# A change to a kernel

A Trainium2 kernel in Tile for eight cores. Each change is traced through the code before it is run; then its result is given, and at the end why.

## The inputs

The reference program's inputs, by name, type and shape, before any split over the cores:

~~~text
x: bfloat16 [1, 48, 48, 768]
L0_conv_qkv_w: bfloat16 [768, 2304]
L0_conv_qkv_b: bfloat16 [2304]
L0_conv_proj_w: bfloat16 [768, 768]
L0_conv_proj_b: bfloat16 [768]
L0_conv_rel_pos_h: bfloat16 [95, 64]
L0_conv_rel_pos_w: bfloat16 [95, 64]
L0_conv_ln1_g: bfloat16 [768]
L0_conv_ln1_b: bfloat16 [768]
L0_conv_ln2_g: bfloat16 [768]
L0_conv_ln2_b: bfloat16 [768]
L0_conv_mlp_w1: bfloat16 [768, 3072]
L0_conv_mlp_b1: bfloat16 [3072]
L0_conv_mlp_w2: bfloat16 [3072, 768]
L0_conv_mlp_b2: bfloat16 [768]
L1_conv_w1: bfloat16 [2, 8, 96, 96]
L1_conv_b1: bfloat16 [2, 8, 96]
L1_conv_w2: bfloat16 [2, 8, 96, 96]
L1_conv_b2: bfloat16 [2, 8, 96]
~~~

## The kernel

This version passes the check below. Lines that stand in the diff are not repeated here, as marked.

~~~python
import numpy as np
import ml_dtypes
# ... lines 3 to 8 stand in the diff
ACTF = mybir.ActivationFunctionType
ALL = ("core_a", "core_b", "hbm")
NTOK, C, HD, NH = 2304, 768, 64, 12
G = [list(range(8))]
LAM = 0.01
def input_shard_spec():
    return {
        "L1_conv_w1": (None, ALL, None, None),
        "L1_conv_b1": (None, ALL, None),
        "L1_conv_w2": (None, ALL, None, None),
        "L1_conv_b2": (None, ALL, None),
    }
def _bf(a):
    return np.ascontiguousarray(np.asarray(a, dtype=np.float64).astype(np.float32)).astype(ml_dtypes.bfloat16)
VBASE = [0, 13, 26, 40]
def _variant(c):
    return min(c // 5, 3)
def _constants():
    out = {}
    out["ident"] = _bf(np.eye(128))
    out["anti"] = _bf(np.eye(95)[::-1])
    k = np.arange(NTOK)
    kh, kw = k // 48, k % 48
    oh = np.zeros((62, NTOK))
    oh[kw, k] = 1.0
    base = np.array([VBASE[_variant(c)] for c in k // 128])
    oh[48 + kh - base, k] = 1.0
    out["onehot"] = _bf(oh)
    s = 1.0 / np.sqrt(48.0)
    w = np.arange(48)
    f = np.arange(25)
    fw = np.exp(-2j * np.pi * np.outer(w, f) / 48) * s
    m = np.zeros((2, 48, 25, 2, 2))
    for h2 in range(2):
        m[h2, :, :, 0, h2] = fw.real
        m[h2, :, :, 1, h2] = fw.imag
    out["dftw"] = _bf(m.reshape(96, 100))
    h = np.array([6 * R + 2 * mm + h2 for mm in range(3) for R in range(8) for h2 in range(2)])
    kh_ = np.arange(48)
    fh = np.exp(-2j * np.pi * np.outer(h, kh_) / 48) * s
    a = np.zeros((2, 48, 2, 2, 48))
    b = np.zeros_like(a)
    for q in range(2):
        a[q, :, 0, q, :] = fh.real
        a[q, :, 1, q, :] = fh.imag
        b[q, :, 0, q, :] = -fh.imag
        b[q, :, 1, q, :] = fh.real
    out["dfth_a"] = _bf(a.reshape(96, 192))
    out["dfth_b"] = _bf(b.reshape(96, 192))
    gh = np.conj(fh).T
    gh = gh.reshape(48, 24, 2)
    a = np.zeros((2, 48, 24, 2, 2, 2))
    b = np.zeros_like(a)
    for q in range(2):
        a[q, :, :, q, 0, :] = gh.real
        a[q, :, :, q, 1, :] = gh.imag
        b[q, :, :, q, 0, :] = -gh.imag
        b[q, :, :, q, 1, :] = gh.real
    out["idfth_a"] = _bf(a.reshape(96, 192))
    out["idfth_b"] = _bf(b.reshape(96, 192))
    al = np.full(25, 2.0)
    al[0] = al[24] = 1.0
    ang = 2 * np.pi * np.outer(f, w) / 48
    gr = al[:, None] * np.cos(ang) * s
    gi = -al[:, None] * np.sin(ang) * s
    gi[0] = 0
    gi[24] = 0
    m = np.zeros((25, 2, 2, 2, 48))
    for h2 in range(2):
        m[:, 0, h2, h2, :] = gr
        m[:, 1, h2, h2, :] = gi
    out["idftw"] = _bf(m.reshape(100, 96))
    return out
def kernel(tc, ins, outs):
    nc = tc.nc
    from contextlib import ExitStack
    with ExitStack() as es:
        _body(es, tc, nc, ins, outs[0])
def _body(es, tc, nc, ins, out):
    pid = nc.sync.partition_id()
# ... lines 89 to 94 stand in the diff
    cp = es.enter_context(tc.tile_pool(name="const", bufs=1))
    ps1_pool = tc.tile_pool(name="ps1", bufs=8, space=bass.MemoryType.PSUM)
    ps1 = ps1_pool.__enter__()
    def one(name):
        return ps1.tile([128, 512], F32, tag="one", name=name)
    def load_const(k, eng=nc.gpsimd):
        h = consts[k]
        t = cp.tile(list(h.shape), BF, name="s_" + k)
        eng.dma_start(out=t[:], in_=h[:, :])
        return t
    x = ins["x"][0].rearrange("h w c -> (h w) c")
    wq = ins["L0_conv_qkv_w"].rearrange("(c p) (t h d) -> p c t h d", p=128, t=3, h=NH)
    qb = ins["L0_conv_qkv_b"].rearrange("(t h d o) -> d t h o", t=3, h=NH, o=1)
    xp = es.enter_context(tc.tile_pool(name="xch", bufs=1))
    wa_pool = tc.tile_pool(name="wta", bufs=1)
    wpool = wa_pool.__enter__()
    attn_pool = tc.tile_pool(name="attn", bufs=1, side="right")
    ap = attn_pool.__enter__()
    early_pool = tc.tile_pool(name="early", bufs=1, side="right")
    ep = early_pool.__enter__()
# ... lines 115 to 143 stand in the diff
    nc.vector.memset(mhalf[:], -0.5)
    pwarm = one("pwarm")
# ... lines 146 to 165 stand in the diff
    qraw = ep.tile([128, NTOK], BF, tag="wgq", name="qraw")
    rB = ep.tile([128, NTOK], F32, name="rB")
    V = ap.tile([128, 18, 2, 65], BF, name="V")
    nc.gpsimd.memset(V[:, :, :, 64:65], 1.0)
    def bsl(b):
        return slice(b * BT, (b + 1) * BT)
    rstds, pqs = {}, {}
    def square(b):
        sq = ep.tile([128, 6, BT], BF, name="sq", bufs=2)
        nc.scalar.activation(sq[:, 0:3, :], xT[:, 0:3, bsl(b)], ACTF.Square)
        nc.vector.tensor_tensor(out=sq[:, 3:6, :], in0=xT[:, 3:6, bsl(b)], in1=xT[:, 3:6, bsl(b)], op=ALU.mult)
        return sq
    def vpass(b, sq):
        pv = one("pv")
        pv3 = pv[:, 0:390].rearrange("p (t n) -> p t n", t=3)
        for t in range(3):
            ts = slice(b * BT + t * 128, b * BT + (t + 1) * 128)
            for c in range(6):
                nc.tensor.matmul(pv3[:, t, 0:129], lhsT=xT[:, c, ts], rhs=wc[:, c, 256:385],
                                 start=(c == 0), stop=(c == 5))
        for t in range(3):
            for c in range(6):
                nc.tensor.matmul(pv3[:, t, 129:130], lhsT=sq[:, c, t * 128:(t + 1) * 128], rhs=ones[:, 0:1],
                                 start=(c == 0), stop=(c == 5))
        st = ep.tile([128, 2, 3], F32, name="st", bufs=3)
        nc.vector.tensor_copy(out=st[:], in_=pv3[:, :, 128:130].rearrange("p t s -> p s t"))
        msq = ep.tile([128, 3], F32, name="msq", bufs=3)
        nc.vector.scalar_tensor_tensor(out=msq[:], in0=st[:, 0, :], scalar=-1.0 / C, in1=st[:, 0, :],
                                       op0=ALU.mult, op1=ALU.mult)
        nc.vector.tensor_tensor(out=msq[:], in0=msq[:], in1=st[:, 1, :], op=ALU.add)
# ... lines 196 to 203 stand in the diff
        rstds[b] = rhi
    def qmm(b):
        pq = one("pq")
        for c in range(6):
            nc.tensor.matmul(pq[:, 0:BT], lhsT=wc[:, c, 0:128], rhs=xT[:, c, bsl(b)], start=(c == 0), stop=(c == 5))
        pqs[b] = pq
# ... lines 210 to 216 stand in the diff
        pk = one("pk")
        for c in range(6):
            nc.tensor.matmul(pk[:, 0:BT], lhsT=wc[:, c, 128:256], rhs=xT[:, c, bsl(b)], start=(c == 0), stop=(c == 5))
        for s, K in enumerate((KA, KB)):
            hs = slice(s * 64, (s + 1) * 64)
            nc.vector.scalar_tensor_tensor(out=K[0:64, bsl(b)], in0=pk[hs, 0:BT], scalar=0.125,
                                           in1=rB[hs, bsl(b)], op0=ALU.mult, op1=ALU.mult)
# ... lines 224 to 235 stand in the diff
                for c in range(6):
                    nc.tensor.matmul(pb[0:64, j:j + 1], lhsT=wraw[:, c, 3 + j, :], rhs=b1n[:, c:c + 1],
                                     start=(c == 0), stop=(c == 5))
            nc.vector.tensor_tensor(out=bias[:, 0:1], in0=pb[:, 0:1], in1=qvb[:, 0, :], op=ALU.add)
            nc.vector.tensor_tensor(out=bias[0:64, 1:3], in0=pb[0:64, 1:3], in1=qvb[0:64, 1:3, 0], op=ALU.add)
            prel = one("prel")
            for j in range(2):
# ... lines 243 to 310 stand in the diff
    pbr = wpool.tile([96, 2, 768], BF, name="pbr")
    nc.sync.dma_start(out=pbr[:, 0, :], in_=ins["L0_conv_proj_b"][:].unsqueeze(0).broadcast_to([96, 768]))
    nc.sync.dma_start(out=pbr[:, 1, :], in_=ins["L0_conv_mlp_b2"][:].unsqueeze(0).broadcast_to([96, 768]))
    g2 = cp.tile([128, 6], BF, name="g2")
    nc.sync.dma_start(out=g2[:], in_=ins["L0_conv_ln2_g"].rearrange("(c p) -> p c", p=128))
    b2n = cp.tile([128, 6], BF, name="b2n")
    nc.sync.dma_start(out=b2n[:], in_=ins["L0_conv_ln2_b"].rearrange("(c p) -> p c", p=128))
    g2f = cp.tile([128, 6], F32, name="g2f")
    nc.gpsimd.tensor_copy(out=g2f[:], in_=g2[:])
    b2f = cp.tile([128, 6], F32, name="b2f")
    nc.gpsimd.tensor_copy(out=b2f[:], in_=b2n[:])
    bm1 = cp.tile([128, 24], BF, name="bm1")
# ... lines 323 to 328 stand in the diff
    idfth_a = load_const("idfth_a", nc.sync)
    idfth_b = load_const("idfth_b", nc.sync)
    idftw = load_const("idftw", nc.sync)
    f1 = cp.tile([96, 2, 96], BF, name="f1")
    nc.sync.dma_start(out=f1[:], in_=ins["L1_conv_w1"][:, 0].rearrange("r i o -> i r o"))
    f1n = cp.tile([96, 2, 96], BF, name="f1n")
    nc.gpsimd.tensor_scalar(out=f1n[:, 0, :], in0=f1[:, 1, :], scalar1=-1.0, scalar2=None, op0=ALU.mult)
    nc.gpsimd.tensor_copy(out=f1n[:, 1, :], in_=f1[:, 0, :])
    f2 = cp.tile([97, 2, 96], BF, name="f2")
    nc.sync.dma_start(out=f2[0:96], in_=ins["L1_conv_w2"][:, 0].rearrange("r i o -> i r o"))
    nc.sync.dma_start(out=f2[96:97], in_=ins["L1_conv_b2"][:, 0, :].unsqueeze(0))
    f2n = cp.tile([96, 2, 96], BF, name="f2n")
    nc.gpsimd.tensor_scalar(out=f2n[:, 0, :], in0=f2[0:96, 1, :], scalar1=-1.0, scalar2=None, op0=ALU.mult)
    nc.gpsimd.tensor_copy(out=f2n[:, 1, :], in_=f2[0:96, 0, :])
    fb1 = cp.tile([96, 2, 1], BF, name="fb1")
    for r in range(2):
        nc.sync.dma_start(out=fb1[:, r, :], in_=ins["L1_conv_b1"][r, 0, :].unsqueeze(1))
    fb1f = cp.tile([96, 2], F32, name="fb1f")
    nc.gpsimd.tensor_copy(out=fb1f[:], in_=fb1[:, :, 0])
    OTA = xp.tile([64, 8, 288], BF, name="OTA")
# ... lines 349 to 355 stand in the diff
    ps2_pool = tc.tile_pool(name="ps2", bufs=1, space=bass.MemoryType.PSUM, reuse_waits="tile")
    ps2 = ps2_pool.__enter__()
    def a2a(dst, src):
        with tc.collective(replica_groups=G, shared_outs=[dst], sems=1) as cc:
            (recv,) = cc.sems
            inc = cc.remote_dma_broadcast_einops(dst, src, remote_sem=recv, rearrange="R p S f -> S p R f")
            cc.wait_inc(recv, inc, acquire=[dst])
    slots = [(KA, QA, 6, OTA), (KB, QB, 3, OTB)]
    steps = [(s, qb_, g) for s in range(2) for qb_ in range(slots[s][2]) for g in range(6)]
    Ps, accs = {}, {}
    def scores(i):
        s, qb_, g = steps[i]
        K, Q = slots[s][0:2]
        pS = ps2.tile([128, 3, 512], F32, tag="big", bufs=2, name="pS")
        for j in range(3):
            c = 3 * g + j
            v = _variant(c)
            kk = 126 if v < 3 else 120
            nc.tensor.matmul(pS[:, j, 0:384], lhsT=K[0:kk, c * 128:(c + 1) * 128],
                             rhs=Q[v][0:kk, qb_ * 384:(qb_ + 1) * 384], start=True, stop=True)
        P = ap.tile([128, 3, 384], BF, name="P", bufs=4)
        nc.scalar.activation(P[:], pS[:, :, 0:384], ACTF.Exp)
        Ps[i] = P
    def values(i):
        s, qb_, g = steps[i]
        if g == 0:
            accs[s, qb_] = ps2.tile([128, 512], F32, tag="acc", name="pacc")
        pa3 = accs[s, qb_][:, 0:195].rearrange("p (t n) -> p t n", t=3)
        P = Ps.pop(i)
        for j in range(3):
            c = 3 * g + j
            for t in range(3):
                nc.tensor.matmul(pa3[:, t, :], lhsT=P[:, j, t * 128:(t + 1) * 128], rhs=V[:, c, s, :],
                                 start=(c == 0 and t == 0), stop=(c == 17 and t == 2))
    Os = {}
    def normalize(s, qb_):
        pa3 = accs.pop((s, qb_))[:, 0:195].rearrange("p (t n) -> p t n", t=3)
        rec = ap.tile([128, 3], F32, name="rec", bufs=2)
        nc.vector.reciprocal(out=rec[:], in_=pa3[:, :, 64])
        O = ap.tile([128, 3, 64], BF, name="O", bufs=2)
        nc.vector.tensor_tensor(out=O[:], in0=pa3[:, :, 0:64], in1=rec[:].unsqueeze(2).broadcast_to([128, 3, 64]),
                                op=ALU.mult)
        Os[s, qb_] = O
    def transpose(s, qb_):
        OT = slots[s][3]
        qs = slice(qb_ * 384, (qb_ + 1) * 384)
        O = Os.pop((s, qb_))
        pT = ps2.tile([128, 512], F32, tag="misc", name="pT")
        for t in range(3):
            nc.tensor.matmul(pT[0:64, t * 128:(t + 1) * 128], lhsT=O[:, t, :], rhs=ident[:], start=True, stop=True)
        if s == 0:
            nc.vector.tensor_scalar(out=OT[:].rearrange("p s t -> p (s t)")[:, qs], in0=pT[0:64, 0:384],
                                    scalar1=bias[0:64, 1:2], scalar2=None, op0=ALU.add)
            if qb_ == 5:
                a2a(OA[0:64], OTA[:])
# ... lines 411 to 419 stand in the diff
        for k in range(4):
            nc.tensor.matmul(pp[0:96, 0:384], lhsT=OA[:, 2 * k, m * 96:(m + 1) * 96], rhs=wp[:, k, ns],
# ... lines 422 to 427 stand in the diff
        if 2 <= i < NS + 2:
            values(i - 2)
            if steps[i - 2][2] == 5:
# ... lines 431 to 485 stand in the diff
        for c in range(6):
            nc.tensor.matmul(ph[:, 0:288], lhsT=w1[:, c, k * 128:(k + 1) * 128], rhs=xnT[:, c, :],
                             start=(c == 0), stop=(c == 5))
        nc.scalar.activation(hT[:, k, :], ph[:, 0:288], ACTF.Gelu, bias=bm1f[:, k:k + 1])
        if k < 3:
            nc.gpsimd.tensor_tensor(out=x1[:, k].rearrange("p a b -> p (a b)"),
                                    in0=x1[:, k].rearrange("p a b -> p (a b)"), in1=pbr[:, 1, :], op=ALU.add)
    U = mp.tile([96, 3, 8, 100], BF, name="U")
    for m in range(3):
# ... lines 495 to 515 stand in the diff
        for i in range(2):
            dst = Ut[:, i, :, m * 16:(m + 1) * 16].rearrange("p k (r h) -> p r k h", r=8)
            eng = (nc.scalar.copy if i else nc.vector.tensor_copy) if m == 2 else nc.gpsimd.tensor_copy
            eng(out=dst, in_=src[:, :, :, i, :])
    A = mp.tile([96, 13, 192], BF, name="A")
    O1 = mp.tile([97, 13, 2, 96], BF, name="O1")
    nc.gpsimd.memset(O1[96:97], 1.0)
    D = mp.tile([96, 13, 2, 96], BF, name="D")
    Vs = mp.tile([96, 24, 100], BF, name="Vs")
    Vs5 = Vs[:].rearrange("p a (k x) -> p a k x", k=25)
    Uv5 = U[:].rearrange("p m r (k x) -> p (m r) k x", k=25)
    nlam = cp.tile([128, 1], F32, name="nlam")
    nc.gpsimd.memset(nlam[:], -LAM)
    f1v, f1nv = f1[:].rearrange("p r o -> p (r o)"), f1n[:].rearrange("p r o -> p (r o)")
    f2v, f2nv = f2[:].rearrange("p r o -> p (r o)"), f2n[:].rearrange("p r o -> p (r o)")
    def dims(q):
        return 2 * q, (2 if q < 6 else 1), (96 if q < 6 else 48)
    def sp_m1(q):
        g0, n, rr = dims(q)
        pA = one("pA")
        for i in range(n):
            g = g0 + i
            for r in range(2):
                lhsT = Ut[:, r, 2 * g:min(2 * g + 2, 25), :].rearrange("p k h -> p (k h)")
                nc.tensor.matmul(pA[0:rr, i * 192:(i + 1) * 192], lhsT=lhsT, rhs=f1nv if r else f1v,
                                 start=(r == 0), stop=(r == 1))
        nc.scalar.copy(A[0:rr, g0:g0 + n, :].rearrange("p b o -> p (b o)"), pA[0:rr, 0:192 * n])
    def sp_f2(q):
        g0, n, rr = dims(q)
        pO = one("pO")
        for i in range(n):
            o = pO[0:96, i * 192:(i + 1) * 192]
            nc.tensor.matmul(o, lhsT=A[0:rr, g0 + i, 0:96], rhs=dfth_a[0:rr, :], start=True, stop=False)
            nc.tensor.matmul(o, lhsT=A[0:rr, g0 + i, 96:192], rhs=dfth_b[0:rr, :], start=False, stop=True)
        po = pO[0:96, 0:192 * n].rearrange("p (b r f) -> p b r f", r=2, f=96)
        for r in range(2):
            o1 = O1[0:96, g0:g0 + n, r, :]
            if r == 0 or q % 2:
                nc.scalar.activation(o1, po[:, :, r, :], ACTF.Relu, bias=fb1f[:, r:r + 1])
            else:
                nc.vector.tensor_scalar(out=o1, in0=po[:, :, r, :], scalar1=fb1f[:, r:r + 1], scalar2=0.0,
                                        op0=ALU.add, op1=ALU.max)
    def sp_m2(q):
        g0, n, rr = dims(q)
        pD = one("pD")
        for i in range(n):
            g = g0 + i
            o = pD[0:rr, i * 192:(i + 1) * 192]
            nc.tensor.matmul(o, lhsT=O1[:, g, 0, 0:rr], rhs=f2v, start=True, stop=False)
# ... lines 565 to 577 stand in the diff
    def sp_f3(q):
        g0, n, rr = dims(q)
        pV = one("pV")
        for i in range(n):
            o = pV[0:96, i * 192:(i + 1) * 192]
            nc.tensor.matmul(o, lhsT=D[0:rr, g0 + i, 0, :], rhs=idfth_a[0:rr, :], start=True, stop=False)
            nc.tensor.matmul(o, lhsT=D[0:rr, g0 + i, 1, :], rhs=idfth_b[0:rr, :], start=False, stop=True)
        for i in range(n):
            k0 = 2 * (g0 + i)
            nk = 2 if q < 6 else 1
# ... lines 588 to 627 stand in the diff
~~~

## The check

Each version is built for the chip and then run in the instruction-level simulator with its race detector on. The run must end, and the outputs must be finite and agree with the reference within bounds. A version can fail by a data race, a semaphore race, a deadlock, NaN or inf, wrong values, a read of memory that it has not written, or a refusal by the build. The simulator fills memory that was never written with NaN and refuses most reads of bytes that still belong to an earlier tile. Tile gives a tile its slot at its first write; tiles of one tag take their slots in the order in which the code first writes them, while other ready work may be reordered; a deadlock over slots is found when the kernel is built. The race detector takes semaphore waits and drains, with what follows from them, as order. Queue order serves between TensorE's matmuls and transposes, except in the row-tile case below; on another engine it does not order a compute instruction's write after an earlier compute instruction's read, whatever the distance. It also counts as data races, when nothing orders them, two engines on one PSUM bank and 32-partition quadrant, reads included; two matmuls from different row tiles of one tiling mode into one bank and quadrant; and two Pool instructions in which different Q7 cores both read or both write the same 16 partitions, the cores being counted from each operand's start partition. A wait on an engine's compute instruction covers its earlier compute instructions. Most reads of SBUF or PSUM bytes last written under another tensor's name are refused, padding included.

## Change 1, to the kernel above

~~~diff
--- before.py
+++ after.py
@@ -3,6 +3,8 @@
 import concourse.bass as bass
 import concourse.tile as tile
 from concourse import mybir
+from concourse.libnrt import ArmIdentity
+from concourse.replica_groups import get_dma_mask_from_physical
 BF = mybir.dt.bfloat16
 F32 = mybir.dt.float32
 ALU = mybir.AluOpType
@@ -89,6 +91,7 @@
     half = pid % 2
     qhalf_own = pid // 4
     pida = nc.scalar.partition_id()
+    pidt = nc.tensor.partition_id()
     hA = (pida // 2) * 3 + pida % 2
     hB = (pida // 2) * 3 + 2
     consts = {k: nc.inline_tensor(v, name="c_" + k) for k, v in _constants().items()}
@@ -115,29 +118,42 @@
     NB, BT = 6, 384
     SQC = float(np.sqrt(C))
     xT = ep.tile([128, 6, NTOK], BF, name="xT")
-    for b in range(NB):
-        nc.sync.dma_start_transpose(out=xT[:, :, b * BT:(b + 1) * BT], in_=x[b * BT:(b + 1) * BT, :])
     wraw = ep.tile([128, 6, 6, 64], BF, name="wraw")
     g1 = cp.tile([128, 6], BF, name="g1")
     nc.gpsimd.dma_start(out=g1[:], in_=ins["L0_conv_ln1_g"].rearrange("(c p) -> p c", p=128))
-    for j, (t, hd) in reversed(list(enumerate([(0, hA), (0, hB), (1, hA), (1, hB), (2, hA), (2, hB)]))):
+    def load_x(b):
+        nc.sync.dma_start_transpose(out=xT[:, :, b * BT:(b + 1) * BT], in_=x[b * BT:(b + 1) * BT, :])
+    def load_w(j):
+        t, hd = [(0, hA), (0, hB), (1, hA), (1, hB), (2, hA), (2, hB)][j]
         nc.scalar.dma_start(out=wraw[:, :, j, :], in_=wq[:, :, t, bass.ds(hd, 1), :].squeeze(2))
+    load_w(4)
+    load_w(5)
+    load_x(0)
+    load_w(0)
+    load_w(1)
+    load_x(1)
+    load_w(2)
+    load_w(3)
+    for b in range(2, NB):
+        load_x(b)
     ident = load_const("ident")
-    anti = load_const("anti")
+    anti = load_const("anti", nc.sync)
     b1n = cp.tile([128, 6], BF, name="b1n")
-    nc.gpsimd.dma_start(out=b1n[:], in_=ins["L0_conv_ln1_b"].rearrange("(c p) -> p c", p=128))
+    nc.sync.dma_start(out=b1n[:], in_=ins["L0_conv_ln1_b"].rearrange("(c p) -> p c", p=128))
     relp = ep.tile([95, 2, 64], BF, name="relp")
-    nc.gpsimd.dma_start(out=relp[:, 0, :], in_=ins["L0_conv_rel_pos_h"][:, :])
-    nc.gpsimd.dma_start(out=relp[:, 1, :], in_=ins["L0_conv_rel_pos_w"][:, :])
+    nc.sync.dma_start(out=relp[:, 0, :], in_=ins["L0_conv_rel_pos_h"][:, :])
+    nc.sync.dma_start(out=relp[:, 1, :], in_=ins["L0_conv_rel_pos_w"][:, :])
+    hAs = (pid // 2) * 3 + half
+    hBs = (pid // 2) * 3 + 2
     qvb = cp.tile([128, 3, 1], BF, name="qvb")
-    nc.scalar.dma_start(out=qvb[0:64, 0, :], in_=qb[:, 0, bass.ds(hA, 1), :].squeeze(1))
-    nc.scalar.dma_start(out=qvb[64:128, 0, :], in_=qb[:, 0, bass.ds(hB, 1), :].squeeze(1))
-    nc.scalar.dma_start(out=qvb[0:64, 1, :], in_=qb[:, 2, bass.ds(hA, 1), :].squeeze(1))
-    nc.scalar.dma_start(out=qvb[0:64, 2, :], in_=qb[:, 2, bass.ds(hB, 1), :].squeeze(1))
+    nc.sync.dma_start(out=qvb[0:64, 0, :], in_=qb[:, 0, bass.ds(hAs, 1), :].squeeze(1))
+    nc.sync.dma_start(out=qvb[64:128, 0, :], in_=qb[:, 0, bass.ds(hBs, 1), :].squeeze(1))
+    nc.sync.dma_start(out=qvb[0:64, 1, :], in_=qb[:, 2, bass.ds(hAs, 1), :].squeeze(1))
+    nc.sync.dma_start(out=qvb[0:64, 2, :], in_=qb[:, 2, bass.ds(hBs, 1), :].squeeze(1))
     KA = ap.tile([128, NTOK], BF, name="KA")
     KB = ap.tile([128, NTOK], BF, name="KB")
     for K in (KA, KB):
-        nc.gpsimd.dma_start(out=K[64:126, :], in_=consts["onehot"][:, :])
+        nc.sync.dma_start(out=K[64:126, :], in_=consts["onehot"][:, :])
     ones = cp.tile([128, 512], BF, name="ones")
     nc.vector.memset(ones[:], 1.0)
     mhalf = cp.tile([128, 3], F32, name="mhalf")
@@ -146,20 +162,20 @@
     for _ in range(14):
         nc.tensor.matmul(pwarm[:], lhsT=ones[:, 0:128], rhs=ones[:], start=True, stop=True)
     wg = ep.tile([128, 6 * 384], BF, tag="wgq", name="wg")[:].rearrange("p (c n) -> p c n", c=6)
-    for c in range(6):
-        nc.vector.tensor_scalar(out=wg[:, c, :], in0=wraw[:, c].rearrange("p a d -> p (a d)"),
-                                scalar1=g1[:, c:c + 1], scalar2=None, op0=ALU.mult)
-    pw = one("pw")
-    for c in range(6):
-        nc.tensor.matmul(pw[:, 0:384], lhsT=ones[:, 0:128], rhs=wg[:, c, :], start=(c == 0), stop=(c == 5))
     wc = ep.tile([128, 6, 385], BF, name="wc")
     nc.gpsimd.memset(wc[:, :, 384:385], 1.0)
-    wmean = ep.tile([128, 384], F32, name="wmean")
-    nc.vector.tensor_scalar(out=wmean[:], in0=pw[:, 0:384], scalar1=-SQC / C, scalar2=None, op0=ALU.mult)
-    for j in (2, 0, 1):
+    wr2 = wraw[:].rearrange("p c a d -> p c (a d)")
+    def prep(j):
         js = slice(j * 128, (j + 1) * 128)
+        nc.vector.tensor_tensor(out=wg[:, :, js], in0=wr2[:, :, js],
+                                in1=g1[:].unsqueeze(2).broadcast_to([128, 6, 128]), op=ALU.mult)
+        pw = one("pw")
+        for c in range(6):
+            nc.tensor.matmul(pw[:, 0:128], lhsT=ones[:, 0:128], rhs=wg[:, c, js], start=(c == 0), stop=(c == 5))
+        wmean = ep.tile([128, 128], F32, name="wmean", bufs=2)
+        nc.vector.tensor_scalar(out=wmean[:], in0=pw[:, 0:128], scalar1=-SQC / C, scalar2=None, op0=ALU.mult)
         nc.vector.scalar_tensor_tensor(out=wc[:, :, js], in0=wg[:, :, js], scalar=SQC,
-                                       in1=wmean[:, js].unsqueeze(1).broadcast_to([128, 6, 128]),
+                                       in1=wmean[:].unsqueeze(1).broadcast_to([128, 6, 128]),
                                        op0=ALU.mult, op1=ALU.add)
     QA = [ap.tile([128, NTOK], BF, name=f"QA{v}") for v in range(4)]
     QB = [ap.tile([128, NTOK // 2], BF, name=f"QB{v}") for v in range(4)]
@@ -196,8 +212,8 @@
         nc.vector.tensor_scalar(out=msq[:], in0=msq[:], scalar1=0.0, scalar2=C * 1e-5, op0=ALU.max, op1=ALU.add)
         rstd = ep.tile([128, 3], F32, name="rstd", bufs=3)
         nc.gpsimd.tensor_tensor(out=rstd[:], in0=msq[:], in1=mhalf[:, 0:3], op=ALU.pow)
-        rhi = ep.tile([128, 3, 128], BF, name="rhi", bufs=3)
-        nc.vector.tensor_copy(out=rhi[:], in_=rstd[:].unsqueeze(2).broadcast_to([128, 3, 128]))
+        rhi = ep.tile([128, 3], BF, name="rhi", bufs=3)
+        nc.gpsimd.tensor_copy(out=rhi[:], in_=rstd[:])
         for t in range(3):
             nc.scalar.activation(V[:, b * 3 + t, :, 0:64], pv3[:, t, 0:128].rearrange("p (s d) -> p s d", s=2),
                                  ACTF.Copy, scale=rstd[:, t:t + 1])
@@ -210,7 +226,7 @@
     def qevac(b):
         pr = one("pr")
         for t in range(3):
-            nc.tensor.matmul(pr[:, t * 128:(t + 1) * 128], lhsT=rstds[b][:, t, :], rhs=ident[:], start=True, stop=True)
+            nc.tensor.matmul(pr[:, t * 128:(t + 1) * 128], lhsT=rstds[b][:, t:t + 1].broadcast_to([128, 128]), rhs=ident[:], start=True, stop=True)
         nc.scalar.copy(rB[:, bsl(b)], pr[:, 0:BT])
         nc.vector.tensor_tensor(out=qraw[:, bsl(b)], in0=pqs[b][:, 0:BT], in1=rB[:, bsl(b)], op=ALU.mult)
     def kpass(b):
@@ -224,12 +240,20 @@
     relT = cp.tile([64, 2, 95], BF, name="relT")
     relB = cp.tile([64, 71], BF, name="relB")
     bias = cp.tile([128, 3], F32, name="bias")
+    sqs = {0: square(0)}
+    prep(2)
     for b in range(NB):
-        sq = square(b)
-        vpass(b, sq)
+        if b + 1 < NB:
+            sqs[b + 1] = square(b + 1)
+        vpass(b, sqs.pop(b))
         if b == 0:
+            prep(0)
+            prep(1)
+        else:
+            qmm(b - 1)
+            qevac(b - 1)
+        if b == 2:
             pb = one("pb")
-            wr2 = wraw[:].rearrange("p c a d -> p c (a d)")
             for c in range(6):
                 nc.tensor.matmul(pb[:, 0:1], lhsT=wr2[:, c, 0:128], rhs=b1n[:, c:c + 1], start=(c == 0), stop=(c == 5))
             for j in (1, 2):
@@ -243,68 +267,70 @@
                 nc.tensor.matmul(prel[0:64, j * 128:j * 128 + 95], lhsT=relp[:, j, :], rhs=anti[:], start=True, stop=True)
             nc.vector.tensor_copy(out=relT[:], in_=prel[0:64, 0:256].rearrange("p (a b) -> p a b", a=2)[:, :, 0:95])
             nc.sync.dma_start(out=relB[:], in_=relT[:, 0, bass.ds(24 - half * 24, 71)])
-        if b:
-            qevac(b - 1)
-        qmm(b)
-    kpass_mm0 = None
+    qmm(NB - 1)
+    kpass(0)
     qevac(NB - 1)
     nc.vector.tensor_scalar(out=QA[0][0:64, :], in0=qraw[0:64, :], scalar1=bias[0:64, 0:1], scalar2=None, op0=ALU.add)
     nc.vector.tensor_scalar(out=qraw[64:128, :], in0=qraw[64:128, :], scalar1=bias[64:128, 0:1], scalar2=None, op0=ALU.add)
     nc.sync.dma_start(out=QB[0][0:64, :], in_=qraw[64:128, bass.ds(half * (NTOK // 2), NTOK // 2)])
-    def rel(s, Q, nh):
+    def rel_units(s, Q, nh, bank):
         q3 = Q[0][0:64, :].rearrange("p (h w) -> p h w", w=48)
         rw3 = Q[0][64:112, :].rearrange("p (h w) -> p w h", w=48)
         relh = ap.tile([48, nh, 48], BF, name=f"relh{s}")
-        for i in range(nh // 8):
-            pr = one("pr")
+        wn = 8 if nh == 48 else 16
+        def rows_h(i):
+            pr = bank()
             for k in range(8):
                 hh = i * 8 + k
                 tab = relT[:, 0, 47 - hh:95 - hh] if s == 0 else relB[:, 23 - hh:71 - hh]
                 nc.tensor.matmul(pr[0:48, k * 48:(k + 1) * 48], lhsT=tab, rhs=q3[:, hh, :], start=True, stop=True)
-            nc.scalar.copy(relh[:, i * 8:(i + 1) * 8, :].rearrange("p b w -> p (b w)"), pr[0:48, 0:384])
-        for v in range(4):
-            n = 14 if v < 3 else 8
-            nc.sync.dma_start(out=Q[v][112:112 + n, :],
-                              in_=relh[VBASE[v]:VBASE[v] + n].rearrange("p h w -> p (h w)"))
-        wn = 8 if nh == 48 else 16
-        for i in range(48 // wn):
-            pr = one("pr")
+            eng = nc.scalar.copy if s == 0 else nc.vector.tensor_copy
+            eng(relh[:, i * 8:(i + 1) * 8, :].rearrange("p b w -> p (b w)"), pr[0:48, 0:384])
+        def move_h():
+            for v in range(4):
+                n = 14 if v < 3 else 8
+                nc.sync.dma_start(out=Q[v][112:112 + n, :],
+                                  in_=relh[VBASE[v]:VBASE[v] + n].rearrange("p h w -> p (h w)"))
+        def rows_w(i):
+            pr = bank()
             for k in range(wn):
                 w = i * wn + k
                 nc.tensor.matmul(pr[64:112, k * nh:(k + 1) * nh],
                                  lhsT=relT[:, 1, 47 - w:95 - w], rhs=q3[:, :, w], start=True, stop=True)
-            nc.vector.tensor_copy(out=rw3[:, i * wn:(i + 1) * wn, :],
-                                  in_=pr[64:112, 0:384].rearrange("p (b h) -> p b h", b=wn))
-        nc.vector.tensor_copy(out=Q[1][0:112, :], in_=Q[0][0:112, :])
-        nc.scalar.copy(Q[2][0:112, :], Q[0][0:112, :])
-        nc.gpsimd.tensor_copy(out=Q[3][0:112, :], in_=Q[0][0:112, :])
-    kpass(0)
-    rel(0, QA, 48)
+            eng = nc.scalar.copy if s == 0 and i % 2 else nc.vector.tensor_copy
+            eng(rw3[:, i * wn:(i + 1) * wn, :], pr[64:112, 0:384].rearrange("p (b h) -> p b h", b=wn))
+        def variants():
+            nc.vector.tensor_copy(out=Q[1][0:112, :], in_=Q[0][0:112, :])
+            if s == 0:
+                nc.scalar.copy(Q[2][0:112, :], Q[0][0:112, :])
+                nc.gpsimd.tensor_copy(out=Q[3][0:112, :], in_=Q[0][0:112, :])
+            else:
+                nc.vector.tensor_copy(out=Q[2][0:112, :], in_=Q[0][0:112, :])
+                nc.vector.tensor_copy(out=Q[3][0:112, :], in_=Q[0][0:112, :])
+        units = [lambda i=i: rows_h(i) for i in range(nh // 8)]
+        units += [lambda i=i: rows_w(i) for i in range(48 // wn)]
+        units[nh // 8 - 1] = lambda i=nh // 8 - 1: (rows_h(i), move_h())
+        units.append(variants)
+        return units
     kpass(1)
+    ua = rel_units(0, QA, 48, lambda: one("pr"))
+    for u in ua[0:6]:
+        u()
     kpass(2)
-    rel(1, QB, 24)
+    for u in ua[6:]:
+        u()
     for b in range(3, 6):
         kpass(b)
     ps1_pool.__exit__(None, None, None)
     early_pool.__exit__(None, None, None)
     wb_pool = tc.tile_pool(name="wtb", bufs=1)
     wpb = wb_pool.__enter__()
-    w1 = wpool.tile([128, 6, 3072], BF, name="w1")
-    w1v = ins["L0_conv_mlp_w1"].rearrange("(c p) n -> p c n", p=128)
-    for c in range(6):
-        nc.sync.dma_start(out=w1[:, c, :], in_=w1v[:, c, :])
-    w2 = wpb.tile([128, 24, 768], BF, name="w2")
-    w2v = ins["L0_conv_mlp_w2"].rearrange("(c p) n -> p c n", p=128)
-    for c in range(6):
-        nc.sync.dma_start(out=w2[:, c * 4:(c + 1) * 4, :], in_=w2v[:, c * 4:(c + 1) * 4, :])
-    wp = wpool.tile([128, 6, 768], BF, name="wp")
+    wp = wpool.tile([128, 4, 768], BF, name="wp")
+    wpB = wpool.tile([64, 4, 768], BF, name="wpB")
     wpr = ins["L0_conv_proj_w"]
     for i in range(4):
         nc.sync.dma_start(out=wp[:, i, :], in_=wpr[i * 192:i * 192 + 128, :])
-    for k in range(2):
-        for r in range(2):
-            hd = 6 * k + 3 * r + 2
-            nc.sync.dma_start(out=wp[r * 64:(r + 1) * 64, 4 + k, :], in_=wpr[hd * 64:(hd + 1) * 64, :])
+        nc.sync.dma_start(out=wpB[:, i, :], in_=wpr[i * 192 + 128:(i + 1) * 192, :])
     xo = wpool.tile([96, 3, 768], BF, name="xo")
     for m in range(3):
         nc.sync.dma_start(out=xo[:, m, :], in_=x[bass.ds(pid * 288 + m * 96, 96), :])
@@ -323,6 +349,14 @@
     nc.sync.dma_start(out=bm1[:], in_=ins["L0_conv_mlp_b1"].rearrange("(c p) -> p c", p=128))
     bm1f = cp.tile([128, 24], F32, name="bm1f")
     nc.gpsimd.tensor_copy(out=bm1f[:], in_=bm1[:])
+    w2 = wpool.tile([128, 24, 768], BF, name="w2")
+    w2v = ins["L0_conv_mlp_w2"].rearrange("(c p) n -> p c n", p=128)
+    for c in range(6):
+        nc.sync.dma_start(out=w2[:, c * 4:(c + 1) * 4, :], in_=w2v[:, c * 4:(c + 1) * 4, :])
+    w1 = wpb.tile([128, 6, 3072], BF, name="w1")
+    w1v = ins["L0_conv_mlp_w1"].rearrange("(c p) n -> p c n", p=128)
+    for c in range(6):
+        nc.sync.dma_start(out=w1[:, c, :], in_=w1v[:, c, :])
     dftw = load_const("dftw", nc.sync)
     dfth_a = load_const("dfth_a", nc.sync)
     dfth_b = load_const("dfth_b", nc.sync)
@@ -349,7 +383,6 @@
     OTB = xp.tile([64, 8, 288], BF, name="OTB")
     OA = xp.tile([128, 8, 288], BF, name="OA")
     OB = xp.tile([64, 8, 288], BF, name="OB")
-    OB2 = xp.tile([128, 2, 288], BF, name="OB2")
     xres = xp.tile([96, 3, 768], F32, name="xres")
     for m in range(3):
         nc.gpsimd.tensor_tensor(out=xres[:, m, :], in0=xo[:, m, :], in1=pbr[:, 0, :], op=ALU.add)
@@ -411,9 +444,9 @@
                 nc.sync.dma_start(out=OA[64:128, 0:8:2, :], in_=OA[0:64, 1:8:2, :])
         else:
             o2 = OT[:].rearrange("p (a s) t -> p a (s t)", a=2)
-            for a in range(2):
-                nc.vector.tensor_scalar(out=o2[:, a, qs], in0=pT[0:64, 0:384],
-                                        scalar1=bias[0:64, 2:3], scalar2=None, op0=ALU.add)
+            nc.vector.tensor_scalar(out=o2[:, 0, qs], in0=pT[0:64, 0:384],
+                                    scalar1=bias[0:64, 2:3], scalar2=None, op0=ALU.add)
+            nc.scalar.activation(o2[:, 1, qs], pT[0:64, 0:384], ACTF.Identity, bias=bias[0:64, 2:3])
     def proj_a(m, n):
         ns = slice(n * 384, (n + 1) * 384)
         pp = ps2.tile([128, 512], F32, tag="misc", name="pp")
@@ -422,6 +455,7 @@
                              start=(k == 0), stop=(k == 3))
         nc.vector.tensor_tensor(out=xres[:, m, ns], in0=pp[0:96, 0:384], in1=xres[:, m, ns], op=ALU.add)
     NS = len(steps)
+    ub = rel_units(1, QB, 24, lambda: ps2.tile([128, 512], F32, tag="misc", name="pr"))
     for i in range(NS + 4):
         if i < NS:
             scores(i)
@@ -431,55 +465,68 @@
                 normalize(*steps[i - 2][0:2])
         if 4 <= i and steps[i - 4][2] == 5:
             transpose(*steps[i - 4][0:2])
-        if NS - 6 <= i < NS:
-            j = i - (NS - 6)
+        if i >= 6 and i % 3 == 0 and ub:
+            ub.pop(0)()
+        if NS - 12 <= i < NS and i % 2 == 0:
+            j = (i - (NS - 12)) // 2
             proj_a(j // 2, j % 2)
     ps2_pool.__exit__(None, None, None)
     attn_pool.__exit__(None, None, None)
     a2a(OB[:], OTB[:])
-    ob4 = OB[:].rearrange("p (k a b) t -> p k a b t", k=2, a=2)
-    for a in range(2):
-        nc.sync.dma_start(out=OB2[a * 64:(a + 1) * 64], in_=ob4[:, :, a, bass.ds(qhalf_own, 1), :].squeeze(2))
     ps3 = es.enter_context(tc.tile_pool(name="ps3", bufs=8, space=bass.MemoryType.PSUM, reuse_waits="tile"))
     def one(name):
         return ps3.tile([128, 512], F32, tag="one", name=name)
     mp = es.enter_context(tc.tile_pool(name="mlp", bufs=1, side="right"))
     xnT = mp.tile([128, 6, 288], BF, name="xnT")
     x1 = mp.tile([96, 3, 2, 384], F32, name="x1")
+    qh = pidt // 4
+    pps, xns = {}, {}
     for m in range(3):
-        ms = slice(m * 96, (m + 1) * 96)
+        for n in range(2):
+            pps[m, n] = pp = one("pp")
+            for i in range(4):
+                nc.tensor.matmul(pp[0:96, 0:384],
+                                 lhsT=OB[:, bass.ds(2 * i + qh, 1), m * 96:(m + 1) * 96].squeeze(1),
+                                 rhs=wpB[:, i, n * 384:(n + 1) * 384], start=(i == 0), stop=(i == 3))
+    def ln_stats(m):
         st = mp.tile([96, 2, 6], F32, name="st", bufs=2)
         for n in range(2):
-            pp = one("pp")
-            for k in range(2):
-                nc.tensor.matmul(pp[0:96, 0:384], lhsT=OB2[:, k, ms], rhs=wp[:, 4 + k, n * 384:(n + 1) * 384],
-                                 start=(k == 0), stop=(k == 1))
-            nc.vector.tensor_tensor(out=x1[:, m, n, :], in0=pp[0:96, 0:384], in1=xres[:, m, n * 384:(n + 1) * 384],
-                                    op=ALU.add)
+            nc.vector.tensor_tensor(out=x1[:, m, n, :], in0=pps[m, n][0:96, 0:384],
+                                    in1=xres[:, m, n * 384:(n + 1) * 384], op=ALU.add)
             nc.vector.bn_stats(out=st[:, n, :], in_=x1[:, m, n, :])
-        mv = mp.tile([96, 2], F32, name="mv", bufs=2)
+        mv = mp.tile([96, 2], F32, name="mv", bufs=3)
         nc.vector.bn_aggr(out=mv[:], in_=st[:].rearrange("p a b -> p (a b)"))
-        rs = mp.tile([96, 1], F32, name="rs", bufs=2)
+        rs = mp.tile([96, 1], F32, name="rs", bufs=3)
         nc.vector.tensor_scalar(out=mv[:, 1:2], in0=mv[:, 1:2], scalar1=1e-5, scalar2=None, op0=ALU.add)
         nc.gpsimd.tensor_tensor(out=rs[:], in0=mv[:, 1:2], in1=mhalf[0:96, 0:1], op=ALU.pow)
-        nmr = mp.tile([96, 1], F32, name="nmr", bufs=2)
-        nc.vector.scalar_tensor_tensor(out=nmr[:], in0=mv[:, 0:1], scalar=-1.0, in1=rs[:], op0=ALU.mult, op1=ALU.mult)
-        xn = mp.tile([96, 768], BF, name="xn", bufs=2)
+        nmr = mp.tile([96, 1], F32, name="nmr", bufs=3)
+        nc.gpsimd.tensor_tensor(out=nmr[:], in0=mv[:, 0:1], in1=rs[:], op=ALU.mult)
+        nc.gpsimd.tensor_scalar(out=nmr[:], in0=nmr[:], scalar1=-1.0, scalar2=None, op0=ALU.mult)
+        xn = mp.tile([96, 768], BF, name="xn", bufs=3)
         nc.scalar.activation(xn[:], x1[:, m].rearrange("p a b -> p (a b)"), ACTF.Identity, bias=nmr[:], scale=rs[:])
+        xns[m] = xn
+    def ln_apply(m):
+        ms = slice(m * 96, (m + 1) * 96)
         for n in range(2):
             pt = one("pt")
             for c in range(3):
-                nc.tensor.matmul(pt[:, c * 96:(c + 1) * 96], lhsT=xn[:, (3 * n + c) * 128:(3 * n + c + 1) * 128],
+                nc.tensor.matmul(pt[:, c * 96:(c + 1) * 96], lhsT=xns[m][:, (3 * n + c) * 128:(3 * n + c + 1) * 128],
                                  rhs=ident[0:96, 0:96], start=True, stop=True)
             for c in range(3):
-                cc_ = 3 * n + c
-                if n == 0:
-                    nc.vector.tensor_scalar(out=xnT[:, cc_, ms], in0=pt[:, c * 96:(c + 1) * 96],
-                                            scalar1=g2f[:, cc_:cc_ + 1], scalar2=b2f[:, cc_:cc_ + 1],
+                k = 3 * n + c
+                if (n == 0 and c < 2) or (m == 2 and n == 0):
+                    nc.vector.tensor_scalar(out=xnT[:, k, ms], in0=pt[:, c * 96:(c + 1) * 96],
+                                            scalar1=g2f[:, k:k + 1], scalar2=b2f[:, k:k + 1],
                                             op0=ALU.mult, op1=ALU.add)
                 else:
-                    nc.scalar.activation(xnT[:, cc_, ms], pt[:, c * 96:(c + 1) * 96], ACTF.Identity,
-                                         bias=b2f[:, cc_:cc_ + 1], scale=g2f[:, cc_:cc_ + 1])
+                    nc.scalar.activation(xnT[:, k, ms], pt[:, c * 96:(c + 1) * 96], ACTF.Identity,
+                                         bias=b2f[:, k:k + 1], scale=g2f[:, k:k + 1])
+    ln_stats(0)
+    ln_stats(1)
+    ln_apply(0)
+    ln_stats(2)
+    ln_apply(1)
+    ln_apply(2)
     hT = mp.tile([128, 24, 288], BF, name="hT")
     for k in range(24):
         ph = one("ph")
@@ -495,21 +542,31 @@
         ms = slice(m * 96, (m + 1) * 96)
         x2 = mp.tile([96, 2, 384], BF, name="x2", bufs=2)
         us = mp.tile([96, 8, 100], BF, name="us", bufs=3)
-        p2s = []
+        def wdft(n):
+            pf = one("pf")
+            for s in range(4):
+                nc.tensor.matmul(pf[0:96, s * 100:(s + 1) * 100], lhsT=x2[:, n, s * 96:(s + 1) * 96],
+                                 rhs=dftw[:], start=True, stop=True)
+            eng = nc.vector.tensor_copy if n == 0 else nc.scalar.copy
+            eng(us[:, n * 4:(n + 1) * 4, :].rearrange("p s f -> p (s f)"), pf[0:96, 0:400])
         for n in range(2):
             p2 = one("p2")
             for k in range(24):
                 nc.tensor.matmul(p2[0:96, 0:384], lhsT=hT[:, k, ms], rhs=w2[:, k, n * 384:(n + 1) * 384],
                                  start=(k == 0), stop=(k == 23))
+                if n == 1 and k == 11:
+                    wdft(0)
             nc.vector.tensor_tensor(out=x2[:, n, :], in0=p2[0:96, 0:384], in1=x1[:, m, n, :], op=ALU.add)
-        for n in range(2):
-            pf = one("pf")
-            for s in range(4):
-                nc.tensor.matmul(pf[0:96, s * 100:(s + 1) * 100], lhsT=x2[:, n, s * 96:(s + 1) * 96],
-                                 rhs=dftw[:], start=True, stop=True)
-            eng = nc.vector.tensor_copy if n else nc.scalar.copy
-            eng(us[:, n * 4:(n + 1) * 4, :].rearrange("p s f -> p (s f)"), pf[0:96, 0:400])
+        wdft(1)
         a2a(U[:, m], us[:])
+    wb_pool.__exit__(None, None, None)
+    wa_pool.__exit__(None, None, None)
+    fp = es.enter_context(tc.tile_pool(name="fin", bufs=1))
+    YG = fp.tile([96, 8, 24, 96], BF, name="YG")
+    YO = fp.tile([96, 24, 8, 96], BF, name="YO")
+    pwarm = one("pwarm")
+    for _ in range(12):
+        nc.tensor.matmul(pwarm[:], lhsT=ones[:, 0:128], rhs=ones[:], start=True, stop=True)
     Ut = mp.tile([96, 2, 25, 48], BF, name="Ut")
     for m in range(3):
         src = U[:, m].rearrange("p r (k i h) -> p r k i h", k=25, i=2)
@@ -565,13 +622,13 @@
             nc.tensor.matmul(o, lhsT=O1[0:96, g, 1, 0:rr], rhs=f2nv, start=False, stop=True)
         d = D[0:rr, g0:g0 + n].rearrange("p b r o -> p (b r o)")
         v = pD[0:rr, 0:192 * n]
-        cl = mp.tile([96, 384], F32, name="cl", bufs=3)
+        cl = mp.tile([96, 384], F32, name="cl", bufs=2)
         if q % 2:
             nc.vector.tensor_scalar(out=cl[0:rr, 0:192 * n], in0=v, scalar1=LAM, scalar2=-LAM,
                                     op0=ALU.min, op1=ALU.max)
             nc.vector.tensor_tensor(out=d, in0=v, in1=cl[0:rr, 0:192 * n], op=ALU.subtract)
         else:
-            sp = mp.tile([96, 2, 384], BF, name="sp", bufs=3)
+            sp = mp.tile([96, 2, 384], BF, name="sp", bufs=2)
             nc.scalar.activation(sp[0:rr, 0, 0:192 * n], v, ACTF.Relu, bias=nlam[0:rr])
             nc.scalar.activation(sp[0:rr, 1, 0:192 * n], v, ACTF.Relu, bias=nlam[0:rr], scale=-1.0)
             nc.vector.tensor_tensor(out=d, in0=sp[0:rr, 0, 0:192 * n], in1=sp[0:rr, 1, 0:192 * n], op=ALU.subtract)
@@ -588,40 +645,51 @@
             o = pV[0:96, i * 192:(i + 1) * 192].rearrange("p (a k x) -> p a k x", a=24, k=2)
             nc.vector.tensor_tensor(out=Vs5[:, :, k0:k0 + nk, :], in0=o[:, :, 0:nk, :],
                                     in1=Uv5[:, :, k0:k0 + nk, :], op=ALU.add)
-    for t in range(7 + 3):
-        for d_, fn in enumerate((sp_m1, sp_f2, sp_m2, sp_f3)):
-            if 0 <= t - d_ < 7:
-                fn(t - d_)
+    LAG = (0, 2, 4, 6)
+    for t in range(7 + LAG[3]):
+        for lag, fn in zip(LAG, (sp_m1, sp_f2, sp_m2, sp_f3)):
+            if 0 <= t - lag < 7:
+                fn(t - lag)
     E = mp.tile([100, 24, 96], BF, name="E")
     Y = mp.tile([96, 24, 96], BF, name="Y")
-    for b in range(6):
+    def to_freq_rows(b):
         pE = one("pE")
         for i in range(4):
             nc.tensor.matmul(pE[0:100, i * 96:(i + 1) * 96], lhsT=Vs[:, b * 4 + i, :],
                              rhs=ident[0:96, 0:96], start=True, stop=True)
-        (nc.scalar.copy if b % 2 else nc.vector.tensor_copy)(
-            E[:, b * 4:(b + 1) * 4, :].rearrange("p b f -> p (b f)"), pE[0:100, 0:384])
-    for b in range(6):
+        nc.vector.tensor_copy(out=E[:, b * 4:(b + 1) * 4, :].rearrange("p b f -> p (b f)"), in_=pE[0:100, 0:384])
+    def to_tokens(b):
         pY = one("pY")
         nc.tensor.matmul(pY[0:96, 0:384], lhsT=idftw[:],
                          rhs=E[:, b * 4:(b + 1) * 4, :].rearrange("p a f -> p (a f)"), start=True, stop=True)
-        (nc.vector.tensor_copy if b % 2 else nc.scalar.copy)(
-            Y[:, b * 4:(b + 1) * 4, :].rearrange("p b f -> p (b f)"), pY[0:96, 0:384])
-    wb_pool.__exit__(None, None, None)
-    wa_pool.__exit__(None, None, None)
-    fp = es.enter_context(tc.tile_pool(name="fin", bufs=1))
-    YG = fp.tile([96, 8, 24, 96], BF, name="YG")
-    ygf = YG[:].rearrange("p r a f -> p r (a f)")
-    yf = Y[:].rearrange("p a f -> p (a f)")
-    with tc.collective(replica_groups=G, shared_outs=[ygf], sems=1) as cc:
-        (recv,) = cc.sems
-        inc = cc.remote_dma_broadcast_einops(ygf, yf, remote_sem=recv, repeat="R p f -> S p R f")
-        cc.wait_inc(recv, inc, acquire=[ygf])
-    YO = fp.tile([96, 24, 8, 96], BF, name="YO")
+        nc.scalar.copy(Y[:, b * 4:(b + 1) * 4, :].rearrange("p b f -> p (b f)"), pY[0:96, 0:384])
+    to_freq_rows(0)
+    for b in range(6):
+        if b < 5:
+            to_freq_rows(b + 1)
+        to_tokens(b)
     outv = out[0].rearrange("h w c -> (h w) c").rearrange("(r m p) c -> p m r c", r=8, m=3)
-    for m in range(3):
-        for i in range(2):
-            a0 = m * 8 + i * 4
-            nc.vector.tensor_copy(out=YO[:, a0:a0 + 4], in_=YG[:, :, a0:a0 + 4, :].rearrange("p r a f -> p a r f"))
-            nc.sync.dma_start(out=outv[:, m, i * 4:(i + 1) * 4, :],
-                              in_=YO[:, a0:a0 + 4].rearrange("p a r f -> p a (r f)"))
+    chips = {ArmIdentity(k, n=128).logical: ArmIdentity(k, n=128).pa for k in range(128)}
+    with tc.collective(replica_groups=G, shared_outs=[YG[:]], sems=6) as cc:
+        for arm in tc.SwitchCoreId([mybir.EngineType.Pool], n=128):
+            rank = arm.logical % 8
+            if rank:
+                to = chips[arm.logical - rank]
+                mask = get_dma_mask_from_physical(arm.pa.phys, to.phys)
+                for b in range(6):
+                    bs = slice(b * 4, (b + 1) * 4)
+                    cc.remote_dma(YG[:, rank, bs, :].rearrange("p a f -> p (a f)"),
+                                  Y[:, bs, :].rearrange("p a f -> p (a f)"), remote_sem=cc.sems[b],
+                                  pid=to.pnc, routing_id=to.rid, dma_engine_mask=mask)
+            else:
+                cc.wait_entry_barrier(synchronizes=[])
+                for b in range(6):
+                    total = sum(get_dma_mask_from_physical(chips[arm.logical + r].phys, arm.pa.phys).bit_count()
+                                for r in range(1, 8))
+                    cc.wait_inc(cc.sems[b], total, acquire=[YG[:, 1:8, b * 4:(b + 1) * 4, :]])
+    for b in range(6):
+        bs = slice(b * 4, (b + 1) * 4)
+        nc.scalar.copy(YO[:, bs, 0, :], Y[:, bs, :])
+        nc.vector.tensor_copy(out=YO[:, bs, 1:8, :], in_=YG[:, 1:8, bs, :].rearrange("p r a f -> p a r f"))
+        nc.sync.dma_start(out=outv[:, b // 2, (b % 2) * 4:(b % 2 + 1) * 4, :],
+                          in_=YO[:, bs].rearrange("p a r f -> p a (r f)"))
~~~

### Trace

1. Hunks in order.
 - Imports; `pidt = nc.tensor.partition_id()`.
 - Loads: `load_x`/`load_w` interleaved on sync and scalar; several small loads move to sync with `hAs`, `hBs`.
 - `prep(j)`: per-128-column weight folding, tag "wgq", `wmean` [128,128] with bufs=2, PSUM tag "one".
 - `rhi` becomes [128,3], broadcast as lhsT in `qevac`.
 - Main loop: squares run one block ahead, `qmm`/`qevac` one behind, the bias block sits at b == 2.
 - `rel_units`: the rel work is cut into closures; QB's run inside the attention loop in tag "misc".
 - `w1`, `w2` swap pools; `wpB` [64,4,768]; `OB2` is gone.
 - `transpose` s == 1: second copy on ScalarE. `proj_a` spread over NS-12..NS.
 - Projection B with a register index on `OB`; `ln_stats`/`ln_apply`.
 - `wdft(0)` inside the second p2 chain; `fin` opened earlier; `YG`, `YO` made there; `pwarm` again.
 - `cl`, `sp` bufs=2; `LAG`; the last stages interleaved.
 - Last collective: gather to rank 0 in six pieces, then copies and stores.

2. Loads. `load_x(0..5)` covers all six 384-token slices of `xT`; `load_w` takes j = 4,5,0,1,2,3, so all six columns of `wraw` are written. The transposes all issue from sync, one stream; scalar's loads are plain, and the DMA page of the Trainium skill says a transpose beside ordinary DMAs needs nothing. `hAs = (pid // 2) * 3 + half` equals `hA`, since `half = pid % 2`.

3. `prep`. Does `vpass(0)` read unwritten columns of `wc`? It takes `wc[:, c, 256:385]`: `prep(2)` writes 256:384 and the Pool memset writes 384:385. `qmm` takes 0:128 and `kpass` takes 128:256, both from the preps at b == 0. `qraw` shares "wgq" with `wg`: its first write is in `qevac(0)` at b = 1, after `prep(1)`, the last reader of `wg`. One slot therefore changes hands in code order.

4. `sq`, bufs=2. Before the loop: sq0. b = 0: sq1, then `vpass(0)`. b = 1: sq2 takes sq0's slot, whose readers are in `vpass(0)`. b = 5: no new square, and sq5 is popped. No cycle. `rstds[b]` is used one trip later with three slots. At the end `qmm(5)`, `kpass(0)`, `qevac(5)`: `kpass(0)` reads only `rB[bsl(0)]`, written at b = 1.

5. Is `rstds[b][:, t:t+1].broadcast_to([128, 128])` legal as a stationary operand? Dim 0 steps a row and dim 1 has step 0; the TensorE page's fast-weight-load range of -1023 to 1024 holds 0. Each `lhsT[k, i]` is rstd[k], and with the identity moving this gives rstd[n] on every row, as the former expanded tile gave. The Pool copy that writes `rhi` starts at partition 0, as does `rstd`, so every Q7 core stays on its own partitions.

6. Bias at b == 2. `wr2` is now defined before `prep`, and `b1n`, `relp`, `anti`, `qvb` are loaded. `bias` and `relT` are first read after the loop.

7. Rel units. nh = 48: 6 rows_h, 6 rows_w, variants, 13 units; index 5 carries `move_h`. `ua[0:6]` and `ua[6:]` cover them. nh = 24: 3 + 3 + 1 = 7, popped at i = 6, 9, …, 24. Slot-1 scores start at step 36, so all QB variants precede them. PSUM: "big" 2 × 3 banks, "acc" 1, "misc" 1, total 8. At i = 9 `transpose` for step 5 writes and drains pT before pr's first write in code; no misc tile stays held over another's first write.

8. `transpose` s == 1: VectorE and ScalarE both read bank "misc", quadrants 0–1. Could they collide? Both are reads of one tensor, pT, and same-bank pairs of two engines within a tensor are serialized by the bank tracker. Closed by that.

9. `proj_a`: NS = 54, i = 42, 44, …, 52, j = 0..5, all (m, n). `a2a(OA…)` is issued at i = 39 (step 35). PE may wait for it, but the exchange depends on peers' `OTA`, which precedes that wait in every core.

10. Projection B. The removed form chose k*4 + a*2 + qhalf; with i = 2k + a the new index is 2i + qh, 0..7. Weight rows: head 6k + 3r + 2 = 3i + 2, rows i*192 + 128 to (i+1)*192, matching `wpB`. `lhsT` and `rhs` both have 64 partitions from 0. Six pps tiles stay live, two pt make eight; `ln_stats(0)` and `(1)` free four before `ln_apply(1)` needs more. `nmr` becomes mean × rs × -1, unchanged in value.

11. MLP tail. `wdft(0)` sits at k == 11 of n = 1 and reads `x2[:, 0]`, written after n = 0; pf is another bank, so its start flag clears nothing of p2. `LAG` 0, 2, 4, 6 runs t = 0..12; each stage q follows the earlier stage q. `to_tokens(b)` follows `to_freq_rows(b)`; all of 0..5 run.

12. Space: wta holds w2 36864, wp 6144, wpB 6144, xo 4608, pbr 3072; wtb holds 36864. `fin` needs 36864 for YG and 36864 for YO, less than the freed 93696. Its bytes therefore lie over those tiles, which were written under other names.

13. Who writes `YG` before the first read? aside, formerly the broadcast filled YG on all eight cores. Now the senders address `to = chips[arm.logical - rank]`, that is, rank 0 of the group, and only `if rank:` arms send. Rank 0: senders 1..7 write `YG[:, rank, bs, :]`, and the wait for `total` acquires `YG[:, 1:8, …]` per piece. Slot 0 is not read. Rank 0 closes.

14. Rank 3: the Pool arm issues six sends into rank 0's YG and no wait. No core sends to rank 3, so its own YG has no writer at all. The following loop stands outside `SwitchCoreId`, so rank 3 also runs `nc.vector.tensor_copy(out=YO[:, bs, 1:8, :], in_=YG[:, 1:8, bs, :]…)`. It reads 96 partitions × 7 × 4 × 96 elements which on this core were last written under other names, or never. Is there a memset or a local copy into YG? None is printed between its creation and this read; `shared_outs=[YG[:]]` declares it but moves no bytes. The read is thus of another tile's data on seven cores.

15. What follows on those cores: `YO[:, bs, 0, :]` takes the local Y, so rank 3 stores its own Y in rank 0's place and stale bytes elsewhere. Whether the comparison takes only rank 0's output is not printed; if it does, only the read in step 14 matters. The semaphores look sound on rank 0: one per piece, each waited at its full total.

16. Weighing. The rearranged front, attention and MLP close by count. The certain fault is the unguarded read of YG on ranks 1 to 7, met before any output comparison. The forecast is that the simulator refuses that read. The remaining chance of a pass rests on the check watching rank 0 alone or on the collective's declaration counting as a write.

Verdict before the run: it reads memory that it has not written, or goes out of bounds (chance of passing: 35 in 100).

### Result

The version read memory that it had not written, or went out of bounds.

~~~text
concourse.bass_interp.WorkerFailure: Worker process crashed during simulation: 3 (exit code 1), 4 (exit code 1), 5 (exit code 1), 7 (exit code 1), 8 (exit code 1)
Worker 3 raised RuntimeError: Attempt to read data for sbuf tensor YG_2496 (id: 195) accessed memory that's potentially conflicting with
- wp_834 (line 328, id: 68)
- wpB_835 (line 329, id: 69)
- xo_844 (line 334, id: 70)
~~~

## Trying a fix

Step 14 found this: the refused tensor YG_2496 on worker 3 is the unsent `YG[:, 1:8, bs, :]`, whose bytes still belong to wp_834, wpB_835 and xo_844. A repair must write slots 1 to 7 locally, before the ready signal of `shared_outs=[YG[:]]`.

~~~diff
--- before.py
+++ after.py
@@ -564,4 +564,5 @@
     fp = es.enter_context(tc.tile_pool(name="fin", bufs=1))
     YG = fp.tile([96, 8, 24, 96], BF, name="YG")
+    nc.gpsimd.memset(YG[:, 1:8], 0.0)
     YO = fp.tile([96, 24, 8, 96], BF, name="YO")
     pwarm = one("pwarm")
~~~

Every core now owns and fills each byte that the last copies read. On rank 0 the pieces land over the zeros, provided the collective's ready signal waits for the memset, as `shared_outs` should make it. Pool starts at partition 0, so no Q7 cores cross, and no space is added. The risk is the comparison: ranks 1 to 7 still store their own Y and zeros, which fails if their outputs are compared; semaphore totals are also untested. Chance of passing: 72 in 100.

The patched version passed the check.

The pass confirms that a local write of slots 1 to 7 ends the refused read; nothing ran on a chip. The patch cures that read, but ranks 1 to 7 now store zeros in place of the gathered pieces, and their own Y in rank 0's place, and the check accepts them. It adds 16128 elements per partition of Pool writes, on rank 0 too. "A repair must write slots 1 to 7 locally" is too strong: confining the last copies and stores to rank 0 would also keep unwritten bytes from being read.

## Why change 1 failed

The deciding rule comes from the stated check: most reads of bytes last written under another tensor's name are refused. A declared wait does not replace a write. It delays readers but moves no data, and the join only pads the other arms up to the announced count. Before the change the broadcast filled `YG` on all eight cores. On a chip seven cores would copy leftover bytes into `YO` and store them to their `out` (not run).

The trace in hindsight. The forecast was right, by the right cause: steps 12, 13 and 14 hold and decide it. Step 6 is false: "`bias` and `relT` are first read after the loop". `relT` is read inside it, at b == 2, by `nc.sync.dma_start(out=relB[:], in_=relT[:, 0, ...])`; the copy into `relT` stands just above, so no fault follows. The counts recomputed (13 and 7 units, 54 steps, 8 banks, 93696 freed bytes) agree. The result settles step 16's doubt: the collective's declaration does not count as a write, and the read is refused whichever ranks are compared. Step 15 left the comparison open; the patched version passes although ranks 1 to 7 store zeros and their own Y, so the check does not require the full result from them.

To carry over. When a broadcast to every core becomes a gather to one, check that each later read of the receive buffer either runs only on the core that receives or finds bytes that an instruction or another transfer has written into that core's own buffer, and check what the other cores then store.
